# A change to a kernel

A Trainium2 kernel in raw Bass. Each change is traced through the code before it is run; then its result is given, and at the end why.

## The inputs

From the reference program:

~~~python
kernel_name = 'mk_flamingo_gated_d1_seqx_r4_8be621'
~~~

The reference program's inputs, by name, type and shape:

~~~text
x: float32 [16, 128, 512]
ctx_1024: float32 [16, 128, 256]
fside_BxSx2_0: float32 [16, 128, 2]
g_xattn: float32 [1]
g_ffn: float32 [1]
L0_xattn_Wq: float32 [512, 512]
L0_xattn_Wkv: float32 [256, 1024]
L0_xattn_Wout: float32 [512, 512]
L0_xattn_bout: float32 [512]
L0_ffn_gate_w: float32 [16, 512]
L0_ffn_w1: float32 [16, 704, 512]
L0_ffn_w2: float32 [16, 512, 352]
L0_ffn_shared_w1: float32 [1408, 512]
L0_ffn_shared_w2: float32 [512, 704]
~~~

## The kernel

This version passes the check below. Parts that the changes do not touch are left out, as marked.

~~~python
# ... lines 1 to 3 stand in the diff
F32 = mybir.dt.float32
F32R = mybir.dt.float32r
I32 = mybir.dt.int32
U32 = mybir.dt.uint32
ALU = mybir.AluOpType
ACT = mybir.ActivationFunctionType
AX = mybir.AxisListType
P = 128
BATCHES = 16
D = 512
DC = D // P
CTX = 256
CC = CTX // P
HEADS = 32
HD = D // HEADS
ANG = 8
GROUPS = 8
TOKENS = BATCHES * P
EXPERTS = 16
TOPK = 6
WIDTH = 352
WC = [(0, 128), (128, 128), (256, 96)]
SHARED = 2
BLOCK = 128
SLOTS = 2
# ... lines 29 to 36 stand in the diff
EPS = 1e-5
SCALE = HD ** -0.5
TWO_PI = 6.283185307179586
TWO_PI_HI = 6.28125
NEWTON = 3
RSQRT_BITS = 1597463007.0
ROUND = 12582912.0
# ... lines 44 to 55 left out
def constants():
    import numpy as np
# ... lines 58 to 73 left out
def need(eng, sem, value):
    if isinstance(value, int) and value <= 0:
        return
    eng.wait_ge(sem, value)
def waits_apart(eng, passed, *waits):
    for sem, v in waits:
        need(eng, sem, v)
    if any(not isinstance(v, int) for _, v in waits):
        eng.sem_inc(passed, 1)
class Chain:
    def __init__(self, eng, sem, per, block):
        self.eng, self.sem, self.per, self.base, self.k = eng, sem, per, block * per, 0
# ... lines 86 to 88 left out
    def sync(self, passed=None, *others):
        if passed:
            waits_apart(self.eng, passed, (self.sem, self.base + self.k), *others)
        else:
            need(self.eng, self.sem, self.base + self.k)
    def end(self):
        assert self.k == self.per, (self.k, self.per)
def rounds(eng, blocks, depth, peeled, one_round):
    def place(r, k):
# ... lines 98 to 105 left out
def build(nc, x, ctx_t, pos, wq, wkv, wout, bout, gates, gate_w, w1, w2, cf, out):
    rows = nc.dram_tensor("expert_rows", (ROWS, ROW), F32, kind="Internal").ap()
    y_rows = nc.dram_tensor("y_rows", (BLOCKS * BLOCK, D), F32, kind="Internal").ap()
    x1_rows = nc.dram_tensor("x1_rows", (BATCHES, P, D), F32, kind="Internal").ap()
    x2_rows = nc.dram_tensor("x2_rows", (BATCHES, P, D), F32, kind="Internal").ap()
    table_dram = nc.dram_tensor("block_table", (BLOCKS, T_N), I32, kind="Internal").ap()
    with ExitStack() as whole:
# ... lines 113 to 118 left out
        def sem(name):
            return whole.enter_context(nc.semaphore(name))
        bank = [whole.enter_context(nc.psum_tensor(f"bank{i}", [P, 512], F32)) for i in range(8)]
        w1_raw, w2_raw = sb(whole, "w1_raw", [P, DC, 2 * WIDTH]), sb(whole, "w2_raw", [P, 3, D])
        w1_hi, w1_lo = ([[sb(whole, f"w1_{part}_{d}_{half}", [P, SLOTS * WIDTH], F32R) for half in range(2)]
                         for d in range(DC)] for part in ("hi", "lo"))
        w2_hi, w2_lo = ([sb(whole, f"w2_{part}_{c}", [P, SLOTS * D], F32R) for c in range(3)] for part in ("hi", "lo"))
        const = sb(whole, "const", [P, C_N])
        table = sb(whole, "table", [1, T_N * BLOCKS], I32)
        ends_i = sb(whole, "ends_i", [P, EXPERTS], I32)
        pad_at = sb(whole, "pad_at", [P, EXPERTS], I32)
        table_p = sb(whole, "table_p", [P, T_N], I32)
        slots_all, y_step = sb(whole, "slots_all", [P, BATCHES * 8]), sb(whole, "y_step", [P, EXPERTS])
        tanh2 = sb(whole, "tanh2", [P, 2])
        ident = const[:, C_ID:C_ID + P]
        w1_in, w2_in = sem("w1_in"), sem("w2_in")
        w_hi_made, w1_made, w2_made = sem("w_hi_made"), sem("w1_made"), sem("w2_made")
        h_mm, y_mm = sem("h_mm"), sem("y_mm")
# ... lines 137 to 143 stand in the diff
        def split_w1(pool, e):
            s = slice(e % SLOTS * WIDTH, (e % SLOTS + 1) * WIDTH)
            halves = [slice(0, WIDTH), slice(WIDTH, 2 * WIDTH)]
            pool.wait_ge(w1_in, 16 * (e + 1))
            for d in range(DC):
                for half in range(2):
                    nc.gpsimd.tensor_copy(w1_hi[d][half][:, s], w1_raw[:, d, halves[half]]).then_inc(w_hi_made, 1)
            for d in range(DC):
                pool.wait_ge(w_hi_made, 11 * e + 2 * d + 2)
                for half in range(2):
                    nc.gpsimd.tensor_tensor(w1_lo[d][half][:, s], w1_raw[:, d, halves[half]],
                                            w1_hi[d][half][:, s].bitcast(F32), ALU.subtract).then_inc(w1_made, 1)
        def split_w2(pool, e):
            s = slice(e % SLOTS * D, (e % SLOTS + 1) * D)
            pool.wait_ge(w2_in, 32 * (e + 1))
            for c, (_, m) in enumerate(WC):
                nc.gpsimd.tensor_copy(w2_hi[c][0:m, s], w2_raw[0:m, c, :]).then_inc(w_hi_made, 1)
            pool.wait_ge(w_hi_made, 11 * (e + 1))
            for c, (_, m) in enumerate(WC):
                nc.gpsimd.tensor_tensor(w2_lo[c][0:m, s], w2_raw[0:m, c, :], w2_hi[c][0:m, s].bitcast(F32),
                                        ALU.subtract).then_inc(w2_made, 1)
        def load_after_split(pool, e):
            pool.wait_ge(w1_made, 8 * e)
            pool.wait_ge(w2_made, 3 * e)
            load_w(nc.gpsimd, e)
        phase_a(nc, sb, sem, bank, const, ident, table, table_dram, table_p, table_in, ends_i, pad_at, pads_out,
                slots_all, y_step, tanh2, scattered, load_w, split_w1, split_w2, load_after_split, twice,
                x, ctx_t, pos, wq, wkv, wout, bout, gates, gate_w, cf, rows, x1_rows, x2_rows)
        phase_b(nc, sb, sem, bank, const, ident, table, table_in, ends_i, pad_at, pads_out, slots_all, y_step, tanh2,
                scattered, split_w1, split_w2, load_after_split, w1_hi, w1_lo, w2_hi, w2_lo, w1_made, w2_made, h_mm, y_mm,
                rows, y_rows, x1_rows, x2_rows, out)
def phase_a(nc, sb, sem, bank, const, ident, table, table_dram, table_p, table_in, ends_i, pad_at, pads_out,
            slots_all, y_step, tanh2, scattered, load_w, split_w1, split_w2, load_after_split, twice,
            x, ctx_t, pos, wq, wkv, wout, bout, gates, gate_w, cf, rows, x1_rows, x2_rows):
    with ExitStack() as st:
# ... lines 179 to 236 left out
        cnt, nblk, ends, past, past_end = (t(n, [P, EXPERTS]) for n in ("cnt", "nblk", "ends", "past", "past_end"))
        over, ends3 = (w[:].rearrange("p a b -> p (a b)")[:, 0:256].rearrange("p (a b) -> p a b", a=EXPERTS) for w in soft)
        tb = t("tb", [P, 8])
# ... lines 240 to 286 left out
        def _(sp):
# ... lines 288 to 294 left out
            def first_pads(experts):
                for e in experts:
                    first = sp.value_load(pad_at[0:1, e:e + 1], min_val=e * CAP, max_val=e * CAP + TOKENS)
                    sp.dma_start(rows[bass.ds(first, P), :], pad_zeros).then_inc(pads_out[0], 16)
            def one_round(at):
                if at(LOAD):
                    b, j, n = at(LOAD)
                    waits_apart(sp, passed_sp, (xn_done, b - 1))
                    if not (isinstance(b, int) and b == 0):
                        sp.dma_start(x_sb[j][:], x[b]).then_inc(x_in[j], 16)
                    waits_apart(sp, passed_sp, (c_lo_done, b))
# ... lines 306 to 314 left out
                if at(PLACE):
                    b, j, n = at(PLACE)
                    waits_apart(sp, passed_sp, (x1_done, b + 1))
                    sp.dma_start(x1_rows[b], x1[:]).then_inc(x1_out, 16)
                    waits_apart(sp, passed_sp, (row_done, b + 1))
                    sp.dma_start(x2_rows[b], row[j][:, 0:D]).then_inc(x2_out[j], 16)
                    if isinstance(b, int) and b == BATCHES - 1:
# ... lines 322 to 325 left out
                        sp.dma_start(table_dram, table_p[0:BLOCKS, :]).then_inc(table_out, 16)
                        first_pads(range(2, 4))
                        sp.wait_ge(table_out, 16)
                        sp.dma_start(table[:], table_dram.rearrange("(a g) c -> a (g c)", a=1)).then_inc(table_in, 16)
            rounds(sp, BATCHES, DEPTH, PEELED, one_round)
            sp.wait_ge(x1_out, BATCHES * 16)
            for j in range(2):
                sp.wait_ge(x2_out[j], BATCHES // 2 * 16)
        @block.gpsimd
        def _(pool):
# ... lines 336 to 341 left out
            def pairs(out_t, cos, sin, chain, done, b):
# ... lines 343 to 347 left out
                g.tensor_tensor(o[:, :, 1], s[:, :, 0], c[:, :, 1], ALU.add).then_inc(done, 1)
            def rsqrt(stat, y, chain_sem, done, b):
# ... lines 350 to 356 left out
                for k in range(NEWTON):
# ... lines 358 to 361 left out
                    last = g.tensor_tensor(y[:], y[:], newt[:], ALU.mult)
# ... lines 363 to 365 left out
                    else:
                        last.then_inc(done, 1)
                ch.end()
            def scatter(b, j, n):
                waits_apart(pool, passed_p, (slot_done, b + 1), (wrow_done, b + 1))
                for k in range(TOPK):
                    g.indirect_dma_start(rows, bass.IndirectOffsetOnAxis(slots[j][:, k:k + 1], 0), row[j][:], None)\
                        .then_inc(scattered[j], 16)
# ... lines 374 to 382 left out
            def one_round(at):
# ... lines 384 to 391 left out
                if at(LOAD):
                    b, j, n = at(LOAD)
                    waits_apart(pool, passed_p, (var1, b + 1), (xn_done, b))
                    rsqrt(mean1, rstd1, newton1, rstd1_done, b)
                if at(TAIL):
                    b, j, n = at(TAIL)
                    waits_apart(pool, passed_p, (var2, b + 1), (row_done, b))
                    rsqrt(mean2, rstd2, newton2, rstd2_done, b)
                if at(PLACE):
                    if isinstance(at(PLACE)[0], int) and at(PLACE)[0] == BATCHES - 1:
                        pool.wait_ge(pv_mm, GROUPS * BATCHES)
# ... lines 403 to 408 left out
        def _(act):
# ... lines 410 to 424 left out
            def attend(at, u):
                if at(ATTEND):
# ... lines 427 to 429 left out
                    for h in range(4):
                        last = a.activation(soft[u % 2][:, h, :], bank[2 + u % 2][:, h * P:(h + 1) * P], ACT.Exp,
                                            bias=smax[u % 2][:, h:h + 1])
                    last.then_inc(exp_done, 1)
# ... lines 434 to 511 left out
        def _(pe):
            def three(dst, lhs, rhs, chunks, lhs_at, rhs_at):
                n = 0
                for c in range(chunks):
                    for l, r in ((0, 0), (0, 1), (1, 0)):
                        last = nc.tensor.matmul(dst, lhs_at(lhs[l], c), rhs_at(rhs[r], c),
# ... lines 518 to 520 left out
            def four_transposes(dst, src):
                for c in range(DC):
                    last = nc.tensor.transpose(dst[:, c * P:(c + 1) * P], src[:, c * P:(c + 1) * P], ident)
# ... lines 524 to 527 left out
            def score_pair(at, u):
                if at(ATTEND):
# ... lines 530 to 534 left out
                    for c in range(2):
                        for w in (u, u + 1):
                            r, ch = 32 * (w % 4), 2 * (w // 4) + c
                            last = nc.tensor.matmul(bank[2 + w % 2][:, c * 2 * P:(c + 1) * 2 * P],
# ... lines 539 to 541 left out
                            if c == 1:
                                last.then_inc(score_mm, 1)
            def probs(at, u):
                of, v = earlier(at, u, 1)
                if of:
# ... lines 547 to 549 left out
                    for h in range(4):
                        last = nc.tensor.transpose(bank[4 + v % 2][:, h * P:(h + 1) * P], soft[v % 2][:, h, :], ident)
                    last.then_inc(prob_mm, 1)
            def values(at, u):
                of, v = earlier(at, u, 2)
                if of:
# ... lines 556 to 563 left out
                    for i in range(4):
                        h = (2 * (v // 4) + i // 2) * 8 + (v % 4) * 2 + i % 2
                        last = nc.tensor.matmul(bank[6 + v // 4][32 * i:32 * i + HD + 1, (v % 4) * P:(v % 4 + 1) * P],
                                                v_one[j][:, h, :], soft_t[v % 2][:, i, :], start=True, stop=True)
                    last.then_inc(pv_mm, 1)
# ... lines 569 to 607 left out
            def project_out(half, b, j, n):
# ... lines 609 to 612 left out
                for c in (2 * half, 2 * half + 1):
                    for l, r in ((0, 0), (0, 1), (1, 0)):
                        last = nc.tensor.matmul(bank[1][:], at_parts[l][:, c, :], o_w[r][:, c, :],
                                                start=(c == 0 and l == 0 and r == 0), stop=(c == DC - 1 and l == 1))
                if half == 1:
                    last.then_inc(o_mm, 1)
# ... lines 619 to 622 left out
            def gate_logits(b, j, n):
# ... lines 624 to 626 left out
                for c in range(DC):
                    nc.tensor.matmul(gate_cols, x2_hi[:, c, :], gate_both[:, c, :], start=(c == 0), stop=False)
                    last = nc.tensor.matmul(gate_cols[:, 0:EXPERTS], x2_lo[:, c, :], gate_hi[:, c, :],
                                            start=False, stop=(c == DC - 1))
                last.then_inc(gate_mm, 1)
# ... lines 632 to 640 left out
            def count():
                pe.wait_ge(seen_done, BATCHES)
# ... lines 643 to 675 left out
        def _(dve):
            v = nc.vector
            def first_angles():
# ... lines 679 to 685 left out
                v.tensor_scalar(ang[:, 1], ang[:, 0], TWO_PI / 4, None, ALU.add).then_inc(angles, 1)
                dve.wait_ge(angles, 3)
                v.tensor_scalar(turn[:], ang[:], 1 / TWO_PI, ROUND, ALU.mult, ALU.add).then_inc(angles, 1)
                dve.wait_ge(angles, 4)
                v.tensor_scalar(turn[:], turn[:], -ROUND, None, ALU.add).then_inc(angles, 1)
# ... lines 691 to 694 left out
                v.scalar_tensor_tensor(out=turn[:], in0=turn[:], scalar=-(TWO_PI - TWO_PI_HI), in1=ang[:],
                                       op0=ALU.mult, op1=ALU.add).then_inc(angles, 1)
# ... lines 697 to 721 left out
            def rotate(src, cos_o, sin_o, b, done):
                s4 = src.rearrange("p (h a c) -> p h a c", h=HEADS, c=2)
                for k, dst in ((1, cos_o), (0, sin_o)):
                    one = sincos[:, k, bass.ds(b, 1), :].rearrange("p o a -> p (o a)")
                    last = v.tensor_tensor(dst[:].rearrange("p (h a c) -> p h a c", h=HEADS, c=2), s4,
                                           one[:, None, :, None].to_broadcast([P, HEADS, ANG, 2]), ALU.mult)
                    last.then_inc(done, 1)
            def load(u, b, j, n):
                if u == 3:
                    dve.wait_ge(x_in[j], 16 * (n + 1))
                    v.bn_stats(stats[:], x_sb[j][:]).then_inc(stats1_done, 1)
                    waits_apart(dve, passed_v, (stats1_done, b + 1), (xn_done, b))
# ... lines 734 to 761 left out
            def normalised_row(b, j, n):
# ... lines 763 to 766 left out
                v.tensor_scalar(row[j][:, 0:D].rearrange("p (q c e) -> p c q e", q=4, c=DC),
                                x1[:].rearrange("p (c q e) -> p c q e", c=DC, q=4), mean2[:, 0:1], rstd2[:, 0:1],
                                ALU.subtract, ALU.mult).then_inc(row_done, 1)
            def tail(u, b, j, n, ch):
                if u in (0, 2):
# ... lines 772 to 777 left out
                    for c in range(2):
                        src, scale = (w.rearrange("p (v a c e) -> p v a c e", v=4, a=2, c=2)[:, :, c]
                                      for w in (bank[6 + k][:], rsum[:, 16 * k:16 * k + 16]))
                        last = v.tensor_tensor(
# ... lines 782 to 785 left out
                        else:
                            last.then_inc(attn_done if k else half_read, 1)
# ... lines 788 to 796 left out
            def residual(b, j, n, ch):
# ... lines 798 to 800 left out
                v.scalar_tensor_tensor(out=x1[:], in0=proj, scalar=tanh2[:, 0:1], in1=x_res[:],
                                       op0=ALU.mult, op1=ALU.add).then_inc(x1_done, 1)
# ... lines 803 to 807 left out
            def gate(u, b, j, n, ch):
# ... lines 809 to 813 left out
                if u == 1:
# ... lines 815 to 821 left out
                    v.tensor_scalar(gneg[:], gmax[:], -1.0, None, ALU.mult).then_inc(gneg_done, 1)
                if u == 3:
# ... lines 824 to 838 left out
                    v.tensor_reduce(mask[:], pick[:].rearrange("p k e -> p e k"), AX.X, ALU.add).then_inc(mask_done, 1)
                    dve.wait_ge(mask_done, b + 1)
                    v.scalar_tensor_tensor(out=row[j][:, ROW_W:ROW_W + EXPERTS], in0=prob[:], scalar=tanh2[:, 1:2],
                                           in1=mask[:], op0=ALU.mult, op1=ALU.mult).then_inc(wrow_done, 1)
                    ch.end()
            def place(b, j, n):
# ... lines 845 to 848 left out
                v.tensor_tensor(seen[:], seen[:], mask[:], ALU.add).then_inc(seen_done, 1)
                ch.sync()
                ch.step(v.tensor_tensor(pick_slot[:], pick[:], slot_e[:, None, :].to_broadcast([P, TOPK, EXPERTS]),
                                        ALU.mult))
                ch.sync()
                ch.step(v.tensor_reduce(slot_f[:, 0:TOPK], pick_slot[:], AX.X, ALU.add))
                ch.sync()
                need(dve, scattered[j], 16 * TOPK * n)
                v.tensor_copy(slots[j][:], slot_f[:]).then_inc(slot_done, 1)
                v.tensor_copy(slots_all[:, bass.ds(b * 8, 8)], slot_f[:]).then_inc(slots_kept, 1)
                ch.end()
            def block_table():
                last = [0]
                def link(ins):
                    last[0] += 1
                    ins.then_inc(table_chain, 1)
                    dve.wait_ge(table_chain, last[0])
                dve.wait_ge(count_mm, 1)
                link(v.tensor_copy(cnt[:], rank_cols))
                v.tensor_tensor(pad_at[:], cnt[:], const[:, C_CAP:C_CAP + EXPERTS], ALU.add).then_inc(pads_done, 1)
                link(v.tensor_tensor(over, cnt[:, :, None].to_broadcast([P, EXPERTS, 16]),
                                     const[:, None, C_THR:C_THR + 16].to_broadcast([P, EXPERTS, 16]), ALU.is_gt))
                link(v.tensor_reduce(nblk[:], over, AX.X, ALU.add))
                link(v.tensor_scalar(nblk[:], nblk[:], 1.0, None, ALU.max))
                link(v.tensor_scalar(y_step[:], nblk[:], float(BLOCK), float(-CAP), ALU.mult, ALU.add))
                link(v.tensor_tensor(ends3, nblk[:, None, :].to_broadcast([P, EXPERTS, EXPERTS]),
                                     const[:, C_TRI:C_TRI + 256].rearrange("p (a c) -> p a c", a=EXPERTS), ALU.mult))
                link(v.tensor_reduce(ends[:], ends3, AX.X, ALU.add))
# ... lines 877 to 883 stand in the diff
                link(v.tensor_scalar(tb[:, 3:4], tb[:, 0:1], float(EXPERTS), float(BLOCK), ALU.is_lt, ALU.mult))
                link(v.tensor_tensor(tb[:, 4:5], tb[:, 2:3], tb[:, 3:4], ALU.mult))
                link(v.tensor_scalar(tb[:, 5:6], tb[:, 0:1], float(EXPERTS), None, ALU.is_ge))
                link(v.scalar_tensor_tensor(out=tb[:, 5:6], in0=tb[:, 5:6], scalar=const[:, C_DUMP:C_DUMP + 1],
                                            in1=tb[:, 4:5], op0=ALU.mult, op1=ALU.add))
                link(v.scalar_tensor_tensor(out=table_p[:, T_ROW:T_ROW + 1], in0=tb[:, 0:1], scalar=float(CAP),
                                            in1=tb[:, 5:6], op0=ALU.mult, op1=ALU.add))
                link(v.tensor_scalar(tb[:, 6:7], tb[:, 0:1], float(EXPERTS - 1), None, ALU.min))
# ... lines 892 to 899 stand in the diff
                gate_ch = Chain(dve, chain_gate, GATE_STEPS, at(PLACE)[0]) if at(PLACE) else None
                for u in range(GROUPS):
                    if at(TAIL) and u == 3:
                        tail(u, *at(TAIL), ch)
                    if at(ATTEND):
                        attend(u, *at(ATTEND))
# ... lines 906 to 918 left out
                    if at(PLACE) and u == 6:
                        place(*at(PLACE))
                        if isinstance(at(PLACE)[0], int) and at(PLACE)[0] == BATCHES - 1:
# ... lines 922 to 924 left out
                    if all(at(k) is None or isinstance(at(k)[0], int) for k in (LOAD, PROJECT)):
                        first_work(at, u)
            rounds(dve, BATCHES, DEPTH, PEELED, one_round)
def phase_b(nc, sb, sem, bank, const, ident, table, table_in, ends_i, pad_at, pads_out, slots_all, y_step, tanh2,
            scattered, split_w1, split_w2, load_after_split, w1_hi, w1_lo, w2_hi, w2_lo, w1_made, w2_made, h_mm, y_mm,
            rows, y_rows, x1_rows, x2_rows, out):
    with ExitStack() as st:
        def two(name, shape, dt=F32):
            return [sb(st, f"{name}{j}", shape, dt) for j in range(2)]
        xr = two("xr", [P, D])
        xw = two("xw", [P, EXPERTS])
        x_t = sb(st, "x_t", [P, DC, P])
        pad_row = sb(st, "pad_row", [P, ROW])
        x_hi, x_lo = two("x_hi", [P, DC, P], F32R), two("x_lo", [P, DC, P], F32R)
        row_w = two("row_w", [P, 1])
        silu, act = two("silu", [P, WIDTH]), two("act", [P, 3 * P])
        a_hi, a_lo = two("a_hi", [P, 3, P], F32R), two("a_lo", [P, 3, P], F32R)
        y = two("y", [P, D])
        x1_t, gath = two("x1_t", [P, D]), two("gath", [P, TOPK, D])
        tree, comb, o_t = sb(st, "tree", [P, 3, D]), two("comb", [P, D]), two("o_t", [P, D])
        past, y_slots = sb(st, "past_ce", [P, BATCHES * 8]), sb(st, "y_slots", [P, BATCHES * 8], U32)
        y_blocks = y_rows.rearrange("(g p) n -> g p n", p=P)
        x_in = [sem(f"xr_in{j}") for j in range(2)]
        xw_in = [sem(f"xw_in{j}") for j in range(2)]
        y_out = [sem(f"y_out{j}") for j in range(2)]
        x1_in = [sem(f"x1_in{j}") for j in range(2)]
        gathered = [sem(f"gathered{j}") for j in range(2)]
        o_out = [sem(f"o_out{j}") for j in range(2)]
        x_turned, x_hi_done, x_lo_done, meta_done = (
            sem(n) for n in ("x_turned", "xe_hi_done", "xe_lo_done", "meta_done"))
        silu_done, act_done, a_mm, a_hi_done, a_lo_done, y_done = (
            sem(n) for n in ("silu_done", "act_done", "a_mm", "a_hi_done", "a_lo_done", "y_done"))
        pad_zero, act_zero, tree_chain, comb_done = sem("pad_zero"), sem("act_zero"), sem("tree_chain"), sem("comb_done")
# ... lines 958 to 966 stand in the diff
            def looped(k, r):
                return lambda d: (2 * k + (r + d), (r + d) % 2, k + (r + d) // 2)
            for i in range(0, LOOP_FROM):
                one_step(i, static(i))
            with eng.Fori(LOOP_FROM // 2, LOOP_TO // 2) as k:
                for r in range(2):
# ... lines 973 to 995 stand in the diff
            def pads(experts):
                for e in experts:
                    first = sp.value_load(pad_at[0:1, e:e + 1], min_val=e * CAP, max_val=e * CAP + TOKENS)
                    sp.dma_start(rows[bass.ds(first, P), :], pad_row[:]).then_inc(pads_out[e // 4], 16)
            def first_row(g):
                return sp.value_load(table[0:1, bass.ds(g * T_N + T_ROW, 1)], min_val=0, max_val=ROWS - BLOCK)
            def quarters(j, of):
                for q in range(4):
# ... lines 1004 to 1045 stand in the diff
                        load(*at(3))
                    elif t + 2 < TILES:
                        load(t + 2, j, n + 1)
                if i is not None and i + 1 in sum_at:
# ... lines 1050 to 1067 stand in the diff
                    nc.gpsimd.tensor_scalar(past[:], slots_all[:], float(e * CAP), y_step[:, e - 1:e],
                                            ALU.is_ge, ALU.mult).then_inc(slot_chain, 1)
                    pool.wait_ge(slot_chain, 2 * n + 1)
# ... lines 1071 to 1093 stand in the diff
                    nc.gpsimd.indirect_dma_start(gath[b % 2][:, k, :], None, y_rows,
                                                 bass.IndirectOffsetOnAxis(y_slots[:, b * 8 + k:b * 8 + k + 1], 0))\
                        .then_inc(gathered[b % 2], 16)
        @block.scalar
        def _(act_e):
            a = nc.scalar
            def y_out_of_psum(t, j, n):
                act_e.wait_ge(y_mm, t + 1)
                need(act_e, y_out[j], 16 * n)
                a.activation(y[j][:], y_bank[:], ACT.Copy).then_inc(y_done, 1)
            def x_high(t, j, n, before):
                act_e.wait_ge(x_turned, t + 1)
                need(act_e, h_mm, before)
                a.activation(x_hi[j][:], x_t[:], ACT.Copy).then_inc(x_hi_done, 1)
            def a_high(g, j, n):
                act_e.wait_ge(a_mm, g + 1)
                need(act_e, y_mm, g - 1)
                a.activation(a_hi[j][:].rearrange("p c n -> p (c n)"), a_bank[:, 0:3 * P], ACT.Copy)\
                    .then_inc(a_hi_done, 1)
            def gate(g, j, n):
                act_e.wait_ge(h_mm, g + 1)
                need(act_e, act_done, g - 1)
                a.activation(silu[j][:], g_bank[:, 0:WIDTH], ACT.Silu).then_inc(silu_done, 1)
            def one_step(i, at):
                if i == 0:
# ... lines 1119 to 1128 stand in the diff
                if live(i, -1):
                    a_high(*at(-1))
                if live(i, 0):
                    gate(*at(0))
            steps(act_e, one_step)
        @block.tensor
        def _(pe):
# ... lines 1136 to 1155 stand in the diff
                    for xx, w in ((x_hi, w1_hi), (x_hi, w1_lo), (x_lo, w1_hi)):
                        for half, to in enumerate((g_bank, u_bank)):
                            last = nc.tensor.matmul(to[:, 0:WIDTH], xx[jt][:, d, :], w[d][half][:, cols],
                                                    start=(d == 0 and xx is x_hi and w is w1_hi),
                                                    stop=(d == DC - 1 and xx is x_lo))
                    if d == 1:
                        next_w2(i, at)
                last.then_inc(h_mm, 1)
            def transpose_act(g, j, n):
                pe.wait_ge(act_done, g + 1)
                need(pe, a_lo_done, g)
                for c in range(3):
                    last = nc.tensor.transpose(a_bank[:, c * P:(c + 1) * P], act[j][:, c * P:(c + 1) * P], ident)
                last.then_inc(a_mm, 1)
            def down(i, at):
                g, j, n = at(-2)
                t, jt, nt = tile(i, at, -2)
                if routed(i, -2):
# ... lines 1174 to 1190 stand in the diff
                                                start=(first and c == 0 and k == 0),
                                                stop=(final and c == 2 and k == 2))
# ... lines 1193 to 1199 stand in the diff
                else:
                    next_w1(i, at)
                if live(i, -1):
                    transpose_act(*at(-1))
                if live(i, 0):
                    up(i, at)
            steps(pe, one_step)
        @block.vector
# ... lines 1208 to 1216 stand in the diff
                need(dve, x_lo_done, t)
                v.transpose(x_t[:].rearrange("p c (i t) -> p i c t", i=4),
                            xr[j][:].rearrange("p (i c e) -> p i c e", i=4, c=DC)).then_inc(x_turned, 1)
            def x_low(t, j, n):
                dve.wait_ge(x_hi_done, t + 1)
                v.tensor_tensor(x_lo[j][:], x_t[:], x_hi[j][:].bitcast(F32), ALU.subtract).then_inc(x_lo_done, 1)
            def a_low(g, j, n):
                dve.wait_ge(a_hi_done, g + 1)
                v.tensor_tensor(a_lo[j][:].rearrange("p c n -> p (c n)"), a_bank[:, 0:3 * P],
                                a_hi[j][:].rearrange("p c n -> p (c n)").bitcast(F32), ALU.subtract)\
                    .then_inc(a_lo_done, 1)
            def gated(i, at):
# ... lines 1229 to 1236 stand in the diff
                                       op0=ALU.mult, op1=ALU.mult).then_inc(act_done, 1)
            def combine_rows(b):
                j = b % 2
                dve.wait_ge(gathered[j], 16 * TOPK * (b // 2 + 1))
                need(dve, comb_done, b)
# ... lines 1242 to 1248 stand in the diff
                dve.wait_ge(tree_chain, links + 3)
# ... lines 1250 to 1267 stand in the diff
                    if routed(i, 1):
                        meta(*at(1))
# ... lines 1270 to 1275 stand in the diff
                    gated(i, at)
                if i is not None and i in sum_at:
                    combine(sum_at[i])
                if i is not None and i + 1 in sum_at:
                    combine_rows(sum_at[i + 1])
            steps(dve, one_step)
def kernel(**inputs):
    import numpy as np
    import concourse.bacc as bacc
    from concourse.bass_utils import run_bass_kernel_spmd
# ... lines 1286 to 1290 left out
    s1 = arr("L0_ffn_shared_w1").reshape(2, SHARED, WIDTH, D).transpose(1, 0, 2, 3).reshape(SHARED, 2 * WIDTH, D)
    w1 = np.concatenate([w1, s1]).transpose(0, 2, 1)
    w1 = np.ascontiguousarray(w1.reshape(-1, DC, P, 2 * WIDTH).transpose(0, 2, 1, 3))
    w2 = arr("L0_ffn_w2")
    s2 = arr("L0_ffn_shared_w2").reshape(D, SHARED, WIDTH).transpose(1, 0, 2)
    w2t = np.concatenate([w2, s2]).transpose(0, 2, 1)
    w2p = np.zeros((w2t.shape[0], 3 * P, D), w2t.dtype)
    w2p[:, :WIDTH] = w2t
# ... lines 1299 to 1319 left out
~~~

## The check

Each version is built for the chip and then run in the instruction-level simulator with its race detector on. The run must end, and the outputs must be finite and agree with the reference within bounds. A version can fail by a data race, a semaphore race, a deadlock, NaN or inf, wrong values, a read of memory that it has not written, or a refusal by the build. The simulator fills memory that was never written with NaN and refuses most reads of bytes that still belong to an earlier tile.

## Change 1, to the kernel above

~~~diff
--- before.py
+++ after.py
@@ -1,3 +1,4 @@
+import math
 from contextlib import ExitStack
 import concourse.bass as bass
 from concourse import mybir
@@ -29,8 +30,11 @@
 CAP = TOKENS + BLOCK
 ROWS = EXPERTS * CAP + 2 * BLOCK
 BLOCKS = TOKENS * TOPK // BLOCK + EXPERTS - 1
-TILES = BLOCKS + BATCHES
+EARLY = 4
+ROUTED_END = EARLY + BLOCKS
+TILES = ROUTED_END + BATCHES
 STEPS = BLOCKS + SHARED * BATCHES
+PLACES = [EXPERTS, *range(EXPERTS), EXPERTS + 1, EXPERTS]
 ROW_W = D
 ROW = D + EXPERTS
 T_EXPERT, T_ROW, T_W1, T_W2, T_N = 0, 1, 2, 3, 4
@@ -137,7 +141,8 @@
         table_in = sem("table_in")
         pads_out = [sem(f"pads_out{k}") for k in range(EXPERTS // 4)]
         scattered = [sem(f"scattered{j}") for j in range(2)]
-        def load_w(eng, e):
+        def load_w(eng, place):
+            e = PLACES[place]
             eng.dma_start(w1_raw[:], w1[e]).then_inc(w1_in, 16)
             eng.dma_start(w2_raw[:, 0:2, :], w2[e, 0:2].rearrange("c p n -> p c n")).then_inc(w2_in, 16)
             eng.dma_start(w2_raw[0:96, 2, :], w2[e, 2, 0:96]).then_inc(w2_in, 16)
@@ -877,7 +882,7 @@
                 block_no = const[:, C_P:C_P + 1]
                 link(v.tensor_scalar(past[:], ends[:], block_no, None, ALU.is_le))
                 link(v.tensor_tensor(past_end[:], past[:], ends[:], ALU.mult))
-                link(v.tensor_copy(ends_i[:], ends[:]))
+                link(v.tensor_scalar(ends_i[:], ends[:], float(EARLY), None, ALU.add))
                 link(v.tensor_reduce(tb[:, 0:1], past[:], AX.X, ALU.add))
                 link(v.tensor_reduce(tb[:, 1:2], past_end[:], AX.X, ALU.max))
                 link(v.tensor_tensor(tb[:, 2:3], block_no, tb[:, 1:2], ALU.subtract))
@@ -892,8 +897,8 @@
                 link(v.tensor_copy(table_p[:, T_EXPERT:T_EXPERT + 1], tb[:, 6:7]))
                 link(v.tensor_tensor(past_end[:], past[:], const[:, C_TURN:C_TURN + EXPERTS], ALU.mult))
                 link(v.tensor_reduce(tb[:, 7:8], past_end[:, 0:EXPERTS - 1], AX.X, ALU.add))
-                link(v.tensor_scalar(table_p[:, T_W1:T_W1 + 1], tb[:, 7:8], float(WIDTH), None, ALU.mult))
-                v.tensor_scalar(table_p[:, T_W2:T_W2 + 1], tb[:, 7:8], float(D), None, ALU.mult)\
+                link(v.tensor_scalar(table_p[:, T_W1:T_W1 + 1], tb[:, 7:8], float(-WIDTH), float(WIDTH), ALU.mult, ALU.add))
+                v.tensor_scalar(table_p[:, T_W2:T_W2 + 1], tb[:, 7:8], float(-D), float(D), ALU.mult, ALU.add)\
                     .then_inc(table_done, 1)
             def one_round(at):
                 ch = Chain(dve, chain_tail, TAIL_STEPS, at(TAIL)[0]) if at(TAIL) else None
@@ -958,9 +963,9 @@
         slot_chain = sem("slot_chain")
         passed, passed_pool, passed_dve = sem("passed"), sem("passed_pool"), sem("passed_dve")
         g_bank, u_bank, a_bank, y_bank = bank[1:5]
-        y_banks = (bank[5], bank[6], bank[4])
+        y_banks = (bank[5], bank[6], bank[7], bank[0], bank[4])
         block = st.enter_context(nc.Block())
-        LOOP_FROM, LOOP_TO = 4, (BLOCKS - 4) // 2 * 2
+        LOOP_FROM, LOOP_TO = EARLY + 4, (ROUTED_END - 4) // 2 * 2
         def steps(eng, one_step):
             def static(i):
                 return lambda d: (i + d, (i + d) % 2, (i + d) // 2)
@@ -973,23 +978,29 @@
                     one_step(None, looped(k, r))
             for i in range(LOOP_TO, STEPS + 2):
                 one_step(i, static(i))
-        finish_at = {min(BLOCKS + SHARED * (b + 1) + (5 - b // 4), STEPS + 1): b
-                     for b in range(BATCHES)}
+        work = [(k, 0, True, True) for k in range(EARLY)] + [(g, None, True, True) for g in range(EARLY, ROUTED_END)]
+        for b in range(BATCHES):
+            halves = (1,) if b < EARLY else (0, 1)
+            work += [(ROUTED_END + b, half, half == halves[0], half == halves[-1]) for half in halves]
+        assert len(work) == STEPS
+        last_step = {t: i for i, (t, half, first, final) in enumerate(work)}
+        def sums_ready(b):
+            return ROUTED_END + 5 + math.ceil((14 * b - 5) / 10)
+        finish_at = {min(max(last_step[ROUTED_END + b] + 3, sums_ready(b) + 1), STEPS + 1): b for b in range(BATCHES)}
         sum_at = {finish_at_step - 1 - (b >= BATCHES - 2): b for finish_at_step, b in finish_at.items()}
-        def tile_of(i):
-            return i if i < BLOCKS else BLOCKS + (i - BLOCKS) // SHARED
-        def starts_tile(i, d):
-            return i is None or (0 <= i + d < STEPS and (i + d < BLOCKS or (i + d - BLOCKS) % SHARED == 0))
-        def ends_tile(i, d):
-            return i is None or (0 <= i + d < STEPS and (i + d < BLOCKS or (i + d - BLOCKS) % SHARED == SHARED - 1))
+        assert len(finish_at) == len(sum_at) == BATCHES
         def live(i, d):
             return i is None or 0 <= i + d < STEPS
         def routed(i, d):
-            return i is None or i + d < BLOCKS
+            return i is None or EARLY <= i + d < ROUTED_END
+        def early(i, d):
+            return i is not None and 0 <= i + d < EARLY
+        def starts_tile(i, d):
+            return i is None or (0 <= i + d < STEPS and work[i + d][2])
         def tile(i, at, d):
-            if i is None or i + d < BLOCKS:
+            if i is None:
                 return at(d)
-            t = tile_of(i + d)
+            t = work[i + d][0]
             return t, t % 2, t // 2
         @block.sync
         def _(sp):
@@ -1004,42 +1015,62 @@
                     sp.dma_start(xr[j][32 * q:32 * q + 32, :].rearrange("t (i n) -> t i n", i=4),
                                  of[:, P * q:P * (q + 1)].rearrange("(i t) n -> t i n", t=32)).then_inc(x_in[j], 16)
             def load(t, j, n):
-                if isinstance(t, int) and t >= BLOCKS:
-                    sp.wait_ge(x_turned, t - 1)
-                    quarters(j, x2_rows[t - BLOCKS])
+                if isinstance(t, int) and not EARLY <= t < ROUTED_END:
+                    need(sp, x_turned, t - 1)
+                    quarters(j, x2_rows[t if t < EARLY else t - ROUTED_END])
                     return
-                first = first_row(t)
-                waits_apart(sp, passed, (x_turned, t - 1), (meta_done, t - 1))
+                first = first_row(t - EARLY)
+                waits_apart(sp, passed, (x_turned, t - 1))
+                waits_apart(sp, passed, (meta_done, t - 1 - EARLY))
                 quarters(j, rows[bass.ds(first, P), 0:D])
                 sp.dma_start(xw[j][:], rows[bass.ds(first, P), D:ROW]).then_inc(xw_in[j], 16)
             def store(t, j, n):
                 waits_apart(sp, passed, (y_done, t + 1))
-                sp.dma_start(y_blocks[t], y[j][:]).then_inc(y_out[j], 16)
+                to = x1_rows[t] if isinstance(t, int) and t < EARLY else y_blocks[t - EARLY]
+                sp.dma_start(to, y[j][:]).then_inc(y_out[j], 16)
+            def load_x1_early(b):
+                need(sp, y_done, b - 1)
+                sp.dma_start(x1_t[b % 2][:], x1_rows[b]).then_inc(x1_in[b % 2], 16)
             def load_x1(b):
                 need(sp, comb_done, b - 1)
+                if b < EARLY:
+                    sp.wait_ge(y_out[b % 2], 16 * (b // 2 + 1))
                 sp.dma_start(x1_t[b % 2][:], x1_rows[b]).then_inc(x1_in[b % 2], 16)
-            sp.wait_ge(table_in, 16)
-            for k in range(2):
-                sp.wait_ge(scattered[k], 16 * TOPK * BATCHES // 2)
-            sp.wait_ge(pads_out[0], 16 * 4)
             for t in range(2):
                 load(t, t, 0)
-            sp.wait_ge(pad_zero, 1)
-            for e in range(2):
-                sp.dma_start(rows[EXPERTS * CAP + e * BLOCK:EXPERTS * CAP + (e + 1) * BLOCK, :], pad_row[:])\
-                    .then_inc(pads_out[0], 16)
+            for b in range(2):
+                load_x1_early(b)
+            def rows_complete():
+                sp.wait_ge(table_in, 16)
+                for k in range(2):
+                    sp.wait_ge(scattered[k], 16 * TOPK * BATCHES // 2)
+                sp.wait_ge(pads_out[0], 16 * 4)
+            def dump_pads():
+                sp.wait_ge(pad_zero, 1)
+                for e in range(2):
+                    sp.dma_start(rows[EXPERTS * CAP + e * BLOCK:EXPERTS * CAP + (e + 1) * BLOCK, :], pad_row[:])\
+                        .then_inc(pads_out[0], 16)
             def one_step(i, at):
                 if i == 0:
                     load(2, 0, 1)
-                if i is not None and i < 3:
-                    pads(range(4 * i + 4, 4 * i + 8))
+                if i == EARLY - 3:
+                    rows_complete()
+                if i == EARLY - 2:
+                    dump_pads()
+                if i is not None and EARLY - 2 <= i < EARLY + 1:
+                    k = i - EARLY + 3
+                    pads(range(4 * k, 4 * k + 4))
+                if i == EARLY:
                     sp.wait_ge(pads_out[0], 16 * 6)
-                    if i > 0:
-                        sp.wait_ge(pads_out[i], 16 * 4)
-                if i == 3:
+                    sp.wait_ge(pads_out[1], 16 * 4)
+                if i == EARLY + 1:
+                    sp.wait_ge(pads_out[2], 16 * 4)
+                if i == EARLY + 2:
                     sp.wait_ge(pads_out[3], 16 * 4)
-                if live(i, -2) and routed(i, -2):
+                if live(i, -2) and (routed(i, -2) or early(i, -2)):
                     store(*at(-2))
+                    if early(i, -2) and early(i, 0):
+                        load_x1_early(i)
                 if i is None or starts_tile(i, 1):
                     t, j, n = tile(i, at, 1)
                     if not isinstance(t, int):
@@ -1050,18 +1081,18 @@
                     load_x1(sum_at[i + 1])
                 if i is not None and i in finish_at:
                     b = finish_at[i]
-                    sp.wait_ge(y_done, BLOCKS + b + 1)
+                    sp.wait_ge(y_done, ROUTED_END + b + 1)
                     sp.dma_start(out[b], o_t[b % 2][:]).then_inc(o_out[b % 2], 16)
             steps(sp, one_step)
             for j in range(2):
                 sp.wait_ge(o_out[j], 16 * BATCHES // 2)
         @block.gpsimd
         def _(pool):
+            for j in range(2):
+                nc.gpsimd.memset(act[j][:], 0.0).then_inc(act_zero, 1)
             for k in range(2):
                 pool.wait_ge(scattered[k], 16 * TOPK * BATCHES // 2)
             nc.gpsimd.memset(pad_row[:], 0.0).then_inc(pad_zero, 1)
-            for j in range(2):
-                nc.gpsimd.memset(act[j][:], 0.0).then_inc(act_zero, 1)
             def find_rows_of_y():
                 for n, e in enumerate(range(EXPERTS - 1, 0, -1)):
                     need(pool, slot_chain, 2 * n)
@@ -1071,23 +1102,28 @@
                     nc.gpsimd.tensor_tensor(slots_all[:], slots_all[:], past[:], ALU.add).then_inc(slot_chain, 1)
                 pool.wait_ge(slot_chain, 2 * (EXPERTS - 1))
                 nc.gpsimd.tensor_copy(y_slots[:], slots_all[:]).then_inc(slot_chain, 1)
-            for e in range(2, EXPERTS + SHARED):
-                if e == 4:
+            for place in range(2, len(PLACES)):
+                if place == 5:
                     find_rows_of_y()
-                last = BLOCKS if e == EXPERTS + SHARED - 1 else \
-                    pool.value_load(ends_i[0:1, e - 2:e - 1], min_val=1, max_val=BLOCKS)
+                before = PLACES[place - 2]
+                if place == 2:
+                    last = EARLY
+                elif before == EXPERTS - 1:
+                    last = ROUTED_END
+                else:
+                    last = pool.value_load(ends_i[0:1, before:before + 1], min_val=EARLY + 1, max_val=ROUTED_END)
                 waits_apart(pool, passed_pool, (h_mm, last))
-                split_w1(pool, e)
+                split_w1(pool, place)
                 waits_apart(pool, passed_pool, (y_mm, last))
-                split_w2(pool, e)
-                if e + 1 < EXPERTS + SHARED:
-                    load_after_split(pool, e + 1)
+                split_w2(pool, place)
+                if place + 1 < len(PLACES):
+                    load_after_split(pool, place + 1)
             pool.wait_ge(slot_chain, 2 * EXPERTS - 1)
             for j in range(2):
-                pool.wait_ge(y_out[j], 16 * ((BLOCKS + 1 - j) // 2))
+                pool.wait_ge(y_out[j], 16 * (EARLY // 2 + (BLOCKS + 1 - j) // 2))
             for b in range(BATCHES):
                 if b == 1:
-                    pool.wait_ge(h_mm, BLOCKS + 4)
+                    pool.wait_ge(h_mm, ROUTED_END + 2)
                 if b >= 2:
                     pool.wait_ge(tree_chain, 3 * (b - 2) + 1)
                 for k in range(TOPK):
@@ -1119,10 +1155,10 @@
                     x_high(0, 0, 0, 0)
                 if starts_tile(i, 1):
                     t, j, n = tile(i, at, 1)
-                    if not isinstance(t, int) or t - 1 < BLOCKS:
+                    if not isinstance(t, int):
                         before = t - 1
                     else:
-                        before = BLOCKS + SHARED * (t - 1 - BLOCKS)
+                        before = last_step[t - 2] + 1 if t >= 2 else 0
                     x_high(t, j, n, before)
                 if live(i, -2) and routed(i, -2):
                     y_out_of_psum(*at(-2))
@@ -1136,20 +1172,26 @@
             w1_reg, w2_reg = pe.alloc_register("w1_columns"), pe.alloc_register("w2_columns")
             def next_w1(i, at):
                 if live(i, 0) and routed(i, 0):
-                    pe.reg_load(w1_reg, table[0:1, bass.ds(at(0)[0] * T_N + T_W1, 1)])
+                    if i == EARLY:
+                        pe.wait_ge(table_in, 16)
+                    pe.reg_load(w1_reg, table[0:1, bass.ds((at(0)[0] - EARLY) * T_N + T_W1, 1)])
             def next_w2(i, at):
                 if live(i, -1) and routed(i, -1):
-                    pe.reg_load(w2_reg, table[0:1, bass.ds(at(-1)[0] * T_N + T_W2, 1)])
+                    pe.reg_load(w2_reg, table[0:1, bass.ds((at(-1)[0] - EARLY) * T_N + T_W2, 1)])
             def up(i, at):
                 g, j, n = at(0)
                 t, jt, nt = tile(i, at, 0)
                 if routed(i, 0):
                     cols = bass.ds(pe.snap(w1_reg, min_val=0, max_val=WIDTH), WIDTH)
                 else:
-                    s = (i - BLOCKS) % SHARED
+                    s = work[i][1]
                     cols = slice(s * WIDTH, (s + 1) * WIDTH)
-                    if t == BLOCKS:
-                        pe.wait_ge(w1_made, 8 * (EXPERTS + s + 1))
+                    if i == 0:
+                        pe.wait_ge(w1_made, 8)
+                    if i == ROUTED_END:
+                        pe.wait_ge(w1_made, 8 * (len(PLACES) - 1))
+                    if t == ROUTED_END + EARLY:
+                        pe.wait_ge(w1_made, 8 * len(PLACES))
                 pe.wait_ge(x_lo_done, t + 1)
                 need(pe, act_done, g)
                 for d in range(DC):
@@ -1174,17 +1216,21 @@
                     cols = bass.ds(pe.snap(w2_reg, min_val=0, max_val=D), D)
                     first = final = True
                 else:
-                    s = (i - 2 - BLOCKS) % SHARED
+                    t, s, first, final = work[i - 2]
                     cols = slice(s * D, (s + 1) * D)
-                    if t == BLOCKS:
-                        pe.wait_ge(w2_made, 3 * (EXPERTS + s + 1))
-                    first, final = s == 0, s == SHARED - 1
+                    if i - 2 == 0:
+                        pe.wait_ge(w2_made, 3)
+                    if i - 2 == ROUTED_END:
+                        pe.wait_ge(w2_made, 3 * (len(PLACES) - 1))
+                    if t == ROUTED_END + EARLY:
+                        pe.wait_ge(w2_made, 3 * len(PLACES))
                 pe.wait_ge(a_lo_done, g + 1)
-                if routed(i, -2):
+                alone = routed(i, -2) or early(i, -2)
+                if alone:
                     need(pe, y_done, t)
                 elif first:
-                    need(pe, y_done, t - 2)
-                to = y_bank if routed(i, -2) else y_banks[(t - BLOCKS) % 3]
+                    need(pe, y_done, t - 4)
+                to = y_bank if alone else y_banks[(t - ROUTED_END) % 5]
                 for c, (_, m) in enumerate(WC):
                     for k, (l, w) in enumerate(((a_hi, w2_hi), (a_hi, w2_lo), (a_lo, w2_hi))):
                         last = nc.tensor.matmul(to[:], l[j][0:m, c, :], w[c][0:m, cols],
@@ -1193,7 +1239,6 @@
                     if c == 0:
                         next_w1(i, at)
                 last.then_inc(y_mm, 1)
-            pe.wait_ge(table_in, 16)
             def one_step(i, at):
                 if live(i, -2):
                     down(i, at)
@@ -1208,9 +1253,11 @@
         def _(dve):
             v = nc.vector
             def meta(t, j, n):
-                e = dve.value_load(table[0:1, bass.ds(t * T_N + T_EXPERT, 1)], min_val=0, max_val=EXPERTS - 1)
-                waits_apart(dve, passed_dve, (act_done, t - 1), (w1_made, 8 * (e + 1)))
-                dve.wait_ge(xw_in[j], 16 * (n + 1))
+                if isinstance(t, int) and t == EARLY:
+                    dve.wait_ge(table_in, 16)
+                e = dve.value_load(table[0:1, bass.ds((t - EARLY) * T_N + T_EXPERT, 1)], min_val=0, max_val=EXPERTS - 1)
+                waits_apart(dve, passed_dve, (act_done, t - 1), (w1_made, 8 * (e + 2)))
+                dve.wait_ge(xw_in[j], 16 * (n - EARLY // 2 + 1))
                 v.tensor_copy(row_w[j][:], xw[j][:, bass.ds(e, 1)]).then_inc(meta_done, 1)
             def turn_x(t, j, n):
                 dve.wait_ge(x_in[j], 4 * 16 * (n + 1))
@@ -1229,8 +1276,8 @@
                 g, j, n = at(0)
                 scale = row_w[j][:, 0:1] if routed(i, 0) else tanh2[:, 1:2]
                 if routed(i, 0):
-                    e = dve.value_load(table[0:1, bass.ds(g * T_N + T_EXPERT, 1)], min_val=0, max_val=EXPERTS - 1)
-                    waits_apart(dve, passed_dve, (w2_made, 3 * (e + 1)), (meta_done, g + 1))
+                    e = dve.value_load(table[0:1, bass.ds((g - EARLY) * T_N + T_EXPERT, 1)], min_val=0, max_val=EXPERTS - 1)
+                    waits_apart(dve, passed_dve, (w2_made, 3 * (e + 2)), (meta_done, g - EARLY + 1))
                 dve.wait_ge(silu_done, g + 1)
                 need(dve, a_mm, g - 1)
                 v.scalar_tensor_tensor(out=act[j][:, 0:WIDTH], in0=silu[j][:], scalar=scale, in1=u_bank[:, 0:WIDTH],
@@ -1242,7 +1289,7 @@
                 v.tensor_tensor(tree[:], gath[j][:, 0:3, :], gath[j][:, 3:6, :], ALU.add).then_inc(tree_chain, 1)
             def combine(b):
                 j, links = b % 2, 3 * b
-                dve.wait_ge(x1_in[j], 16 * (b // 2 + 1))
+                dve.wait_ge(x1_in[j], 16 * (EARLY // 2 + b // 2 + 1))
                 dve.wait_ge(tree_chain, links + 1)
                 v.tensor_tensor(tree[:, 0, :], tree[:, 0, :], tree[:, 1, :], ALU.add).then_inc(tree_chain, 1)
                 v.tensor_tensor(tree[:, 2, :], tree[:, 2, :], x1_t[j][:], ALU.add).then_inc(tree_chain, 1)
@@ -1250,18 +1297,21 @@
                 v.tensor_tensor(comb[j][:], tree[:, 0, :], tree[:, 2, :], ALU.add).then_inc(comb_done, 1)
             def finish(b):
                 j = b % 2
-                dve.wait_ge(y_mm, BLOCKS + SHARED * (b + 1))
+                dve.wait_ge(y_mm, last_step[ROUTED_END + b] + 1)
                 dve.wait_ge(comb_done, b + 1)
                 need(dve, o_out[j], 16 * (b // 2))
-                v.tensor_tensor(o_t[j][:], y_banks[b % 3][:], comb[j][:], ALU.add).then_inc(y_done, 1)
-            dve.wait_ge(table_in, 16)
+                v.tensor_tensor(o_t[j][:], y_banks[b % 5][:], comb[j][:], ALU.add).then_inc(y_done, 1)
+            def add_early(k, j, n):
+                dve.wait_ge(y_mm, k + 1)
+                dve.wait_ge(x1_in[j], 16 * (n + 1))
+                need(dve, y_out[j], 16 * n)
+                v.tensor_tensor(y[j][:], y_bank[:], x1_t[j][:], ALU.add).then_inc(y_done, 1)
             dve.wait_ge(act_zero, 2)
             def one_step(i, at):
                 if i is not None and i in finish_at and i != STEPS:
                     finish(finish_at[i])
                 if i == 0:
                     turn_x(0, 0, 0)
-                    meta(0, 0, 0)
                     x_low(0, 0, 0)
                 if starts_tile(i, 1):
                     turn_x(*tile(i, at, 1))
@@ -1270,6 +1320,8 @@
                     x_low(*tile(i, at, 1))
                 if live(i, -1):
                     a_low(*at(-1))
+                if early(i, -2):
+                    add_early(*at(-2))
                 if i == STEPS:
                     finish(finish_at[i])
                 if live(i, 0):
~~~

### Trace

1. Hunks in order.
 - Constants: EARLY=4, BLOCKS=2048*6/128+15=111, ROUTED_END=115, TILES=131, STEPS=143, PLACES of 19 entries.
 - `load_w`: place mapped to expert.
 - `ends_i`: plus 4. T_W1/T_W2: column slot flipped.
 - `y_banks`: three become five (5, 6, 7, 0, 4). LOOP_FROM=8, LOOP_TO=110.
 - `work`, `last_step`, `finish_at`, `sum_at`, `routed`, `early`, `tile`.
 - Sync: early loads from x2_rows, early x1 loads, stores to x1_rows, `rows_complete`, pads moved.
 - GpSimd: `act` memset before the `scattered` waits; place loop; y_out and h_mm counts.
 - ScalarE: `before`. TensorE: table_in moved, w1/w2 waits, y_done distance 4. VectorE: `meta`, `gated`, `combine`, `finish`, `add_early`.

2. Work list. Early 0..3, routed 4..114, b=0..3 one step each (115..118), b=4..15 two each (119..142). Total 4+111+4+24=143=STEPS, so the assert holds. For b>=4, last_step is 112+2b; b=15 gives 142.

3. Weight slots. Place 0 (expert 16) is slot 0, and early steps use half 0. Expert e is place e+1, slot (e+1)%2. The table gives `-WIDTH*x+WIDTH`: expert 0 (x=0) gets 352, slot 1; expert 1 gets 0. Place 17 (expert 17) is slot 1 for half 1; place 18 (expert 16 again) is slot 0 for half 0. All agree. The snap bounds 0..WIDTH cover both.

4. Overwriting weights. Place 2 waits h_mm and y_mm >= 4, the last reads of place 0. Place 3 waits `ends_i[0]`, which now includes 4. Place 17 waits the end of expert 14 (place 15, slot 1). Place 18 has before=15 and waits 115. `min_val=EARLY+1` fits, as every expert has at least one block. Readers wait `8*(e+2)` and `3*(e+2)`, the counts after place e+1. Late: 8*18 and 3*18 at step 115, then 8*19 and 3*19 at tile 119. Steps 115..118 read slot 1 only, while place 18 fills slot 0.

5. Does the worst case deadlock, with one block each for experts 0 and 1? `meta(5)` on VectorE step 4 waits w1_made 24, which needs h_mm 4. `up(3)` needs x_lo_done 4 and act_done 3, both from VectorE step 2. `meta(6)` at step 5 needs place 3, behind split_w2 of place 2, behind y_mm 4. `down(3)` at TensorE step 5 needs y_done 3 (`add_early(2)`, VectorE step 4) and a_lo_done 4 (step 4). No cycle.

6. Early output. `add_early(0)` waits y_mm 1 and x1_in[0] 16; `down(1)` waits y_done 1, so bank 4 is free. `load_x1_early(2)` waits y_done 1, after x1_t[0] was read. Its read of x1_rows[2] completes before `store(2)`, since add_early waited x1_in. y[0] is reused by tile 2 after y_out[0] 16, and by ScalarE's tile 4 after `16*n` = 32. The stores therefore serialize on each y_out.

7. Table and rows. Sync: `rows_complete` at i=1 precedes `load(4)` in that step. TensorE waits table_in at i=4 before its first reg_load. VectorE waits at t=4 in `meta`, called at i=3. Loads of tiles 4, 5, 6 touch experts up to 2, covered by pads_out[0] 64. Tile 7 (block 3) waits 96 and pads_out[1]; step 5 waits pads_out[2], step 6 pads_out[3]. Block b belongs to expert <= b, so the pads arrive in time. The xw wait `n-2+1` gives 16 for tile 4; meta_done t-5 frees xw for tile t.

8. Static end. Loop steps are 8..109; at(3) peaks at 112, at(-2) starts at 6, all routed. finish_at is 121,122,124,125,127,128,129,131,132,134,135,137,139,141,143,144. sum_at is 120,121,123,124,126,127,128,130,131,133,134,136,138,140,141,142. Both have 16 distinct keys, and 143=STEPS is present for the late `finish`.

9. Five banks. Batch b>=5 waits y_done 111+b, exactly after finish(b-5), which is 115+(b-5)+1. b=4 uses bank 4 and waits 115, after ScalarE read tile 114. Cycle test: down for b=5 is at TensorE step 123, finish(0) at VectorE step 121; b=8: 129 against 125; b=11: 135 against 129. TensorE never blocks before the step in which that finish sits. finish(15) at 144 needs y_mm 143, done by `down(142)` in step 144.

10. Can finish(0) raise y_done while ScalarE still owes increments, satisfying `store(114)` wrongly? finish(0) waits comb_done 1, hence gathered, hence y_out[0]>=16*58 and y_out[1]>=16*57. These are all 115 stores (58 even, 57 odd), each issued after its own y_done. So y_done is 115 before finish(0); no semaphore race there.

11. x1 again: `combine` waits `16*(2+b//2+1)`; b=0 gives 48 after two early loads. `load_x1(0)` waits y_out[0] 16, so the amended x1_rows[0] is in DRAM. The value is x1 + shared half 0; half 1 is added by the late bank. For b>=4 both halves are in the bank. `tanh2[:, 1:2]` scales the early act. The sums are complete once.

12. x_hi reuse: `before = last_step[t-2]+1`; t=2 gives 1, t=121 gives last_step[119]+1=121. The loop keeps t-1. Correct. y_blocks is indexed t-4, so y_slots needs no shift.

13. Riskier: memory shared between phases. Phase A's `row[j]` and `slots[j]` feed indirect DMAs that no printed line of phase A waits for at its end. Before, Sync and GpSimd waited `scattered` before filling phase B buffers. Now xr, x_t, x_hi, x_lo, silu, act and x1_t can be written first. The Trainium skill on DMA says only the completion semaphore shows that a DMA is finished. If those bytes overlap `row`, this is a data race. The allocations of phase A (within 179 to 236) and its GpSimd ending (403 to 408) are left out, so overlap cannot be shown. `pad_row`, unlike `act`, stays behind the wait. This remains open.

14. Weighing. Counts, slots, banks and step orders all close. The only unresolved place is step 13, resting on unseen addresses. The riskiest printed access is the five-bank reuse, closed by `need(pe, y_done, t - 4)`. The forecast is a pass, with a data race through the phase overlap as the alternative.

Verdict before the run: it passes the check (chance of passing: 66 in 100).

### Result

The version passed the check.

## Why change 1 passed

A near version failed with a data race:

~~~text
RaceCondition: Single-core race (core 0)
READ(pad_row) without proper synchronization with prior op WRITE(pad_row) which is Pool instruction #612, but this READ is only synchronized with Pool instructions through #611. The current op is SDMA packets on HWDGE queue of SP (qSPDynamicHW) engines 0,1,2,3,4,5,6,7,8,9,10,11,12,13,14,15 (#117 on engine 0).
Prior Instruction I-5724 :  PL Memset wait:S[scattered1]>=768 out=[dt.float32@pad_row_set:[[528, 128], [1, 528]]] mode=Const constant=0  update:S[pad_zero]++1
[cut]
~~~

From that version to this one:

~~~diff
--- before.py
+++ after.py
@@ -1056,4 +1056,6 @@
                 if i == EARLY - 3:
                     rows_complete()
+                if i == EARLY - 2:
+                    dump_pads()
                 if i is not None and EARLY - 2 <= i < EARLY + 1:
                     k = i - EARLY + 3
@@ -1076,6 +1078,4 @@
                     elif t + 2 < TILES:
                         load(t + 2, j, n + 1)
-                if i == EARLY - 2:
-                    dump_pads()
                 if i is not None and i + 1 in sum_at:
                     load_x1(sum_at[i + 1])
~~~

The easiest place to break was the first read of `pad_row`. GpSimd zeroes it only after both `scattered` waits and signals with `pad_zero`. Sync waits for that signal in one printed place, `sp.wait_ge(pad_zero, 1)`, which the change moves from before the step loop into `dump_pads()`.

At i=2 (`EARLY - 2`) the same step also runs `pads(...)` with k=1. This starts four DMAs for experts 4 to 7, and they read `pad_row[:]`. In the passing version `dump_pads()` stands above `pads`, so its wait covers those reads and every later one on Sync.

The near version runs `dump_pads()` later in the step. Its message names a READ of `pad_row` on the SP queue against Pool's memset, instruction I-5724, which waits `scattered1` >= 768 (16*6*8) and raises `pad_zero`. Sync's own waits in `rows_complete()` cover the same scatters, but nothing that follows the memset. The four DMAs of `pads` are likely the reading ones: the message does not name the source line, but only the order of these two calls differs.

The rule comes from the message and the code: a DMA may read `pad_row` only once the engine that starts it is synchronized with the memset, here by a wait that the memset's increment satisfies. Experts 0 to 3 are padded in phase A from `pad_zeros`, so they do not depend on it.

The trace in hindsight. The pass rests on the counts of steps 2 to 12, which recount correctly: 143 steps, 58 and 57 stores, and 16 distinct keys in both `finish_at` and `sum_at`.

The trace did not reach the most fragile order. Step 7 follows the `pads_out` waits but never asks which wait covers the memset of `pad_row`. Step 13 notes only that the memset stays behind `scattered`. Step 14 names the five-bank reuse as riskiest; that reuse is sound, but the near run points to `pad_zero`.

Step 13 rested on left-out allocations and the unseen end of phase A. The result settles its doubt for this build in the simulator: the race detector reported nothing there. It says nothing about the chip.

To carry over. When a wait that stood before a loop is moved into a helper called inside one step, list every reader of the buffer it protects, and check that the helper is called before the first of them in that same step.
